# A change to a kernel

A Trainium2 kernel in raw Bass. Each change is traced through the code before it is run; then its result is given, and at the end why.

## The inputs

From the reference program:

~~~python
kernel_name = 'mk_seq_preln_d2_jaxref_r8_1d98d2'
~~~

The reference program's inputs, by name, type and shape:

~~~text
L0_attn_hidden_states: float32 [2, 512, 256]
L0_attn_w_qkv: float32 [256, 8192]
L0_attn_w_z: float32 [256, 4096]
L0_attn_w_b: float32 [256, 32]
L0_attn_w_a: float32 [256, 32]
L0_attn_w_out: float32 [4096, 256]
L0_attn_conv_w: float32 [8192, 4]
L0_attn_dt_bias: float32 [32]
L0_attn_A_log: float32 [32]
L0_attn_norm_weight: float32 [128]
L0_ffn_classifier_w: float32 [12, 256]
L0_ffn_e_score_correction_bias: float32 [12]
L0_ffn_gate_w: float32 [8, 128, 256]
L0_ffn_up_w: float32 [8, 128, 256]
L0_ffn_down_w: float32 [8, 256, 128]
L1_attn_w_attn: float32 [256, 768]
L1_attn_w_proj: float32 [256, 256]
L1_ffn_gate_w: float32 [16, 256]
L1_ffn_w1: float32 [16, 176, 256]
L1_ffn_w2: float32 [16, 256, 176]
L1_ffn_w3: float32 [16, 176, 256]
L1_ffn_sw1: float32 [352, 256]
L1_ffn_sw2: float32 [256, 352]
L1_ffn_sw3: float32 [352, 256]
~~~

## The kernel

This version passes the check below. Parts that the changes do not touch are left out, as marked.

~~~python
from contextlib import ExitStack
import concourse.bass as bass
import numpy as np
from concourse import mybir
ALU = mybir.AluOpType
ACT = mybir.ActivationFunctionType
F32 = mybir.dt.float32
F32R = mybir.dt.float32r
BF16 = mybir.dt.bfloat16
U32 = mybir.dt.uint32
AX_X = mybir.AxisListType.X
P = 128
B, S, D = 2, 512, 256
KT = D // P
CH = S // P
NT = B * CH
# ... lines 17 to 26 left out
HALF = P // 2
MERGE = (16, 32, 64)
MASKS = len(MERGE) - 1
KEPT = (1, 0, 2, 3)
NORM_EPS = 1e-6
# ... lines 32 to 44 stand in the diff
    c[:, C_IDENT:C_IDENT + P] = np.eye(P)
    c[:, C_LE:C_LE + P] = r[:, None] <= r[None, :]
    c[:, C_GT:C_GT + P] = r[:, None] > r[None, :]
    c[:, C_ONES:C_ONES + P] = 1.0
    order = np.concatenate([np.arange(32 * q, 32 * q + 32) for q in KEPT])
    for l, s in enumerate(MERGE[:MASKS]):
        col = np.arange(HALF)
        at = order if l == 0 else 2 * (r // s) * s
        c[:, C_LEVEL + l * HALF:C_LEVEL + (l + 1) * HALF] = (at[:, None] // s) == 2 * (col[None, :] // s)
# ... lines 54 to 59 stand in the diff
    v = ap.unsqueeze(axis)
    shape = list(v.shape)
    shape[axis] = n
    return v.broadcast_to(shape)
class Core:
    def __init__(self, nc, ctx):
        self.nc, self.ctx = nc, ctx
        self.x = self.sb("x", [P, NT, D])
        self.xn = self.sb("xn", [P, NT, D])
        self.xnT = self.sb("xnT", [P, KT, NT * P])
        self.cst = self.sb("cst", [P, C_COLS])
        self.stats = self.sb("stats", [P, NT, 6])
        self.mv = self.sb("mv", [P, NT, 2])
# ... lines 73 to 79 stand in the diff
        self.norms = 0
        self.router0, self.bias0 = self.sb("router0", [P, KT, MOE0.E]), self.sb("bias0", [P, MOE0.E])
        self.s_gates, self.s_router0 = (ctx.enter_context(nc.semaphore(f"in_{n}")) for n in ("gates", "router0"))
    def sb(self, name, shape, dt=F32):
# ... lines 84 to 91 stand in the diff
        r = k.norms
        k.norms += 1
        block = ctx.enter_context(nc.Block())
        if load:
            x_dram, cst_dram, w_ab_dram, dt_bias_dram, a_log_dram, router_dram, bias_dram = load
# ... lines 97 to 106 left out
        def _(dve):
            if load:
# ... lines 109 to 111 left out
            for n in range(NT):
                dve.wait_ge(stat, NT * r + n + 1)
                dve.bn_aggr(k.mv[:, n, :], k.stats[:, n, :]).then_inc(mvs, 1)
            dve.wait_ge(mvs, NT * (r + 1))
# ... lines 116 to 122 stand in the diff
                dve.tensor_copy(k.xnT[:, 0, q * 512:(q + 1) * 512],
                                ps[2 * q][:, :, :].rearrange("p a b -> p (a b)")).then_inc(taken, 1)
        @block.gpsimd
# ... lines 126 to 134 stand in the diff
        def _(pe):
            for q in range(2):
# ... lines 137 to 143 stand in the diff
        def _(act):
            for q in range(2):
                act.wait_ge(turned, 4 * r + 2 * q + 2)
                act.activation(k.xnT[:, 1, q * 512:(q + 1) * 512],
                               ps[2 * q + 1][:, :, :].rearrange("p a b -> p (a b)"), ACT.Copy).then_inc(taken, 1)
def phase_gates(k, sc):
    nc = k.nc
    N = NT * HV
    with ExitStack() as ctx:
        def sb(name, shape):
            return ctx.enter_context(nc.sbuf_tensor(f"gt_{name}", shape, F32))
        def sem(name):
            return ctx.enter_context(nc.semaphore(f"gt_{name}"))
# ... lines 157 to 163 left out
        proj, chain, g_ready, cum, exps, ea_ready, e_ready, absd, bneg, eb_ready = (
            sem(n) for n in ("proj", "chain", "g_ready", "cum", "exps", "ea_ready", "e_ready",
# ... lines 166 to 194 left out
        def _(dve):
            done = [0]
            def link(ins):
                done[0] += 1
                ins.then_inc(chain, 1)
                dve.wait_ge(chain, done[0])
# ... lines 201 to 248 left out
BLK = 16
# ... lines 250 to 272 left out
        self.ps = 1 - self.s
        self.pi = 0 if kind == "pro" else i if s == 0 else i + 1
def phase_delta(k, sc, w_head_dram, w_out_dram, norm_w_dram):
    nc = k.nc
    with ExitStack() as ctx:
        def sb(name, shape, dt=F32):
            return ctx.enter_context(nc.sbuf_tensor(f"dr_{name}", shape, dt))
        def bank(name, shape):
            return ctx.enter_context(nc.psum_tensor(f"dr_{name}", shape, F32))
        def sem(name):
            return ctx.enter_context(nc.semaphore(f"dr_{name}"))
# ... lines 284 to 308 left out
        X = sb("X", [P, NU, HALF])
# ... lines 310 to 322 left out
        o, osq, core, cT = (k.xn[:, 2 * n:2 * n + 2].rearrange("p n d -> p (n d)").rearrange("p (u d) -> p u d", u=U)
                            for n in range(4))
# ... lines 325 to 341 left out
        s_D, s_dl, s_O, s_o, s_ss, s_fac, s_core, s_pool_f = (
            sem(n) for n in ("D", "dl", "O", "o", "ss", "fac", "core", "pool_f"))
# ... lines 344 to 347 left out
        s_nw, s_zero = sem("nw"), sem("zero")
# ... lines 349 to 355 left out
        def use(at, name, before=0):
# ... lines 357 to 362 left out
        def on_bank(at, name, before=0):
# ... lines 364 to 391 left out
        def taken(eng, at, names, before=0):
# ... lines 393 to 412 left out
        def half(h):
# ... lines 414 to 418 left out
        def _(sp):
# ... lines 420 to 427 left out
            sp.wait_ge(s_zero, N_ZERO)
# ... lines 429 to 445 left out
            def gath(at):
# ... lines 447 to 449 left out
                for j in range(NB):
                    rows = slice(j * BLK, (j + 1) * BLK)
                    sp.dma_start(blocks[0][j].rearrange("u r j -> r u j"),
                                 nl[rows, :, kept(j):kept(j) + BLK]).then_inc(s_blocks, 16)
# ... lines 454 to 462 left out
            def scatx(at):
                sp.wait_ge(s_x, count(16 * (at.PH + 1)))
                for j in range(0, NB, 2):
                    rows, cols = slice(kept(j), kept(j) + BLK), slice(j * BLK, (j + 1) * BLK)
                    sp.dma_start(X16[rows, :, cols], blocks[1][j].rearrange("u r j -> r u j")).then_inc(s_X, 16)
            def scaty(at):
                sp.wait_ge(s_y, count(16 * (at.PH + 1)))
                for j in range(NB):
                    rows = slice(j * BLK, (j + 1) * BLK)
# ... lines 472 to 476 left out
        def _(pool):
            pool.memset(raw[0][:, 0:TAPS - 1], 0.0).then_inc(s_zero, 1)
            pool.memset(raw[1][:, 0:TAPS - 1], 0.0).then_inc(s_zero, 1)
            pool.memset(c_rqa[:], 1.0 / (DH * DH)).then_inc(s_zero, 1)
            pool.memset(c_rqh[:], DH ** -0.5).then_inc(s_zero, 1)
            pool.memset(c_eps[:], NORM_EPS).then_inc(s_zero, 1)
            pool.memset(X16[:], 0.0).then_inc(s_zero, 1)
            pool.memset(X[:], 0.0).then_inc(s_zero, 1)
            pool.memset(X64[:], 0.0).then_inc(s_zero, 1)
            pool.memset(V[0][:], 0.0).then_inc(s_zero, 1)
            pool.memset(V[1][:], 0.0).then_inc(s_zero, 1)
            pool.memset(none[:], 0.0).then_inc(s_zero, 1)
            pool.memset(T[:], 0.0).then_inc(s_zero, 1)
            pool.wait_ge(s_zero, N_ZERO - 1)
            pool.memset(T[:, 0::BLK + 1], 1.0).then_inc(s_zero, 1)
            pool.wait_ge(s_zero, N_ZERO)
# ... lines 493 to 560 left out
        def _(act):
            act.wait_ge(s_zero, 2)
# ... lines 563 to 580 left out
            def keys_r(at, b):
                ps, free = filled(act, at, f"keys{b}")
                act.activation(ktok[at.ps][:, :, b, :], ps[:], ACT.Copy).then_inc(free, 1)
            junk = tmp[0][:].rearrange("p (c d) -> p c d", c=CH)
            def summing(at, name):
# ... lines 586 to 588 left out
                wait(act, s_ssq, SUMS * at.PH + sum(CH - (stem(n) == "qsq") for n in before))
# ... lines 590 to 614 left out
            def turned(at):
                act.wait_ge(s_lane, NLANE * (at.PH + 1))
                act.wait_ge(s_yz, at.PH + 1)
                act.activation(TT[:].rearrange("p (j i) -> p j i", j=BLK), T[:].rearrange("p (i j) -> p j i", j=BLK),
                               ACT.Copy).then_inc(s_TT, 1)
            def m_last(at, h):
                act.wait_ge(s_Vp[h], 3 * at.H + 3)
                act.activation(V[h][0:HALF], pairs(h, HALF)[0:HALF, :, 0], ACT.Copy).then_inc(s_V[h], 1)
            def a_last(at, h):
                act.wait_ge(s_Yp[h], 3 * at.H + 3)
                act.activation(Y[at.s][0:HALF, half(h), HALF:], pairs(h, HALF)[0:HALF, :, 0],
                               ACT.Copy).then_inc(s_merged[h], 1)
# ... lines 627 to 629 left out
            def a_mid(at, h):
# ... lines 631 to 633 left out
                act.activation(Y[at.s][64:96, half(h), 96:], ps[32:64, :, 1], ACT.Copy).then_inc(s_merged[h], 1)
# ... lines 635 to 646 left out
            def dl_(at, c):
# ... lines 648 to 651 left out
                act.activation(dl[:], pA[:], ACT.Copy).then_inc(s_dl, 1)
# ... lines 653 to 669 left out
        def _(dve):
# ... lines 671 to 773 left out
            def m(at, lh):
# ... lines 775 to 779 left out
                rows = slice(0, HALF if l else P)
# ... lines 781 to 791 left out
            def xa(at, h):
                dve.wait_ge(s_merged[h], 3 * at.H + 1)
                dve.transpose(X[0:32, half(h), 0:32], Y[at.s][0:32, half(h), 0:32])
                dve.transpose(X[32:64, half(h), 32:64], Y[at.s][64:96, half(h), 64:96]).then_inc(s_xa[h], 1)
            def xb(at, h):
# ... lines 797 to 799 left out
                dve.transpose(X64[0:32, half(h), 0:32], Y[at.s][0:32, half(h), 32:64]).then_inc(s_xb[h], 1)
# ... lines 801 to 851 left out
        def _(pe):
# ... lines 853 to 916 left out
            def v(at, lh):
# ... lines 918 to 921 left out
                else:
                    pe.wait_ge(s_Y, 16 * NB * (at.H + 1))
                    if isinstance(at.H, int):
                        pe.wait_ge(s_zero, N_ZERO)
                rows = slice(0, HALF if l else P)
# ... lines 927 to 931 left out
            def y(at, lh):
# ... lines 933 to 939 left out
                left, rows = (X16, X, X64)[l], slice(0, HALF if l else P)
# ... lines 941 to 982 left out
            def update(at, c):
# ... lines 984 to 986 left out
                taken(pe, at, [f"keys{b}" for b in range(B)], 1)
# ... lines 988 to 997 left out
            def project(at, c):
                s = at.s
                ps = fill(at, f"project{c}")
                if on_bank(at, f"core{c}")[0] != on_bank(at, f"project{c}")[0]:
                    taken(pe, at, [f"core{c}"])
# ... lines 1003 to 1011 left out
class Moe:
    def __init__(self, tag, routed, zero, parts, inter, chunks, scale):
        self.tag = tag
        self.routed, self.zero = routed, zero
        self.E = routed + zero
        self.shared = parts
        self.NE = routed + parts
        self.chunks, self.ic = chunks, inter // chunks
        self.inter, self.scale = inter, scale
# ... lines 1021 to 1027 stand in the diff
    NI = QS * m.chunks
    ND = NT // 2
    with ExitStack() as ctx:
        def sb(name, shape, dt=F32):
            return ctx.enter_context(nc.sbuf_tensor(f"{m.tag}_{name}", shape, dt))
        def bank(name, shape):
            return ctx.enter_context(nc.psum_tensor(f"{m.tag}_{name}", shape, F32))
        def sem(name):
            return ctx.enter_context(nc.semaphore(f"{m.tag}_{name}"))
# ... lines 1037 to 1041 left out
        lg, ex, pr, bi, one, hot = (sb(n, [P, NT, m.E]) for n in ("lg", "ex", "pr", "bi", "one", "hot"))
        v8, i8f = sb("v8", [P, NT, 8]), sb("i8f", [P, NT, 8])
        i8 = sb("i8", [P, NT, 8], U32)
# ... lines 1045 to 1050 left out
        pd = [bank(f"pd{i}", [P, 2, D]) for i in range(2)]
        logits, shifted, exped, chain, s_gu, s_sil, s_h, s_col, s_down, s_add = (
            sem(n) for n in ("logits", "shifted", "exped", "chain", "gu", "sil", "h", "col",
# ... lines 1054 to 1062 left out
        def _(sp):
# ... lines 1064 to 1066 left out
            with sp.Fori(0, PAIRS - 1) as i:
                for s in range(2):
                    nxt, done = sp.snap(2 * i + (s + 2)), sp.snap(ND * (2 * i + s + 1))
                    src = w_dram[bass.ds(nxt, 1)].rearrange("e p n -> (e p) n")
# ... lines 1071 to 1112 left out
        def _(act):
            act.wait_ge(shifted, 1)
            act.activation(ex[:], lg[:], ACT.Exp).then_inc(exped, 1)
# ... lines 1116 to 1122 left out
        def _(dve):
            done = [0]
            def link(ins):
                done[0] += 1
                ins.then_inc(chain, 1)
                dve.wait_ge(chain, done[0])
# ... lines 1129 to 1134 left out
            link(dve.tensor_tensor(pr[:], ex[:], over(rinv[:], 2, m.E), ALU.mult))
# ... lines 1136 to 1141 left out
            for n in range(NT):
                ins = dve.max_index(i8[:, n, :], v8[:, n, :], pick[:, n, :])
            link(ins)
            link(dve.tensor_copy(i8f[:], i8[:]))
            iota = over(k.c(C_IOTA, m.E), 1, NT)
            link(dve.tensor_tensor(hot[:], iota, over(i8f[:, :, 0], 2, m.E), ALU.is_equal))
            for t in range(1, TOP):
# ... lines 1149 to 1152 left out
            if m.zero:
                link(dve.tensor_reduce(wz[:], wt[:, m.routed:m.E].rearrange("p e n -> p n e"), AX_X, ALU.add))
                for n in range(NT):
                    ins = dve.scalar_tensor_tensor(k.x[:, n, :], k.xn[:, n, :], wz[:, n:n + 1], k.x[:, n, :],
                                                   ALU.mult, ALU.add)
                link(ins)
            def body(e, i, s):
                dve.tensor_copy(wcol[s][:], wt[:, bass.ds(e, 1)].rearrange("p e n -> p (e n)")).then_inc(s_col, 1)
# ... lines 1161 to 1173 left out
                    ins.then_inc(s_add, 1)
            experts(dve, body)
# ... lines 1176 to 1195 stand in the diff
    GROUP = 2
    NGRP = NT // GROUP
    with ExitStack() as ctx:
        def sb(name, shape, dt=F32):
            return ctx.enter_context(nc.sbuf_tensor(f"so_{name}", shape, dt))
        def bank(name, shape):
            return ctx.enter_context(nc.psum_tensor(f"so_{name}", shape, F32))
        def sem(name):
            return ctx.enter_context(nc.semaphore(f"so_{name}"))
        mx, sm, rinv = sb("mx", [P, NT]), sb("sm", [P, NT]), sb("rinv", [P, NT])
        lg, exs, pr = (sb(n, [P, NT, E]) for n in ("lg", "exs", "pr"))
        v8, i8 = sb("v8", [P, NT, 8]), sb("i8", [P, NT, 8], U32)
        i2 = sb("i2", [P, NT, TOP])
        hot = sb("hot", [P, NT, TOP, E])
# ... lines 1210 to 1214 left out
        spots = sb("spots", [P, NT, TOP, E])
        pos_f = sb("pos_f", [P, NT, TOP])
        pos = sb("pos", [P, NT, TOP], U32)
# ... lines 1218 to 1224 stand in the diff
        h = [sb(f"h{i}", [P, m.inter]) for i in range(2)]
        hT = [sb(f"hT{i}", [P, m.chunks, P]) for i in range(2)]
        ps_gu = [bank(f"gup{i}", [P, 512]) for i in range(2)]
        ps_h = [bank(f"ht{i}", [P, 512]) for i in range(2)]
# ... lines 1229 to 1242 stand in the diff
        @block.sync
        def _(sp):
            for g in range(len(FETCH) - 1):
                if g == 0:
# ... lines 1247 to 1255 stand in the diff
                sp.dma_start(rows[:, GROUP * g:GROUP * (g + 1)], k.x[:, GROUP * g:GROUP * (g + 1)]).then_inc(s_stored, 16)
            sp.wait_ge(s_stored, 16 * NGRP)
        @block.gpsimd
        def _(pool):
            pool.wait_ge(ex.s_clear, 16)
# ... lines 1261 to 1273 stand in the diff
                j = ORDER1[t][2]
                g = max(i for i in range(len(FETCH) - 1) if FETCH[i] <= j)
                if j == FETCH[g]:
                    pe.wait_ge(s_xs[g], 16)
                if j >= 2:
                    pe.wait_ge(s_xT, j - 1)
                for kt in range(KT):
                    mm = pe.transpose(ps_x[j % 2][:, kt * P:(kt + 1) * P], xt[:, j, kt * P:(kt + 1) * P], k.c(C_IDENT))
                mm.then_inc(s_xt, 1)
            def gate_up(t, e):
                if t >= 2:
                    pe.wait_ge(s_h, t - 1)
                if routed(t):
                    pe.wait_ge(s_xT, ORDER1[t][2] + 1)
                n = ORDER1[t][2]
                for kt in range(KT):
                    x = xT[n % 2][:, kt, :] if routed(t) else k.xnT[:, kt, n * P:(n + 1) * P]
# ... lines 1291 to 1300 left out
            def down(t, e):
                pe.wait_ge(s_hT, t + 1)
                if t >= 2:
                    pe.wait_ge(s_out, t - 1)
                for c in range(m.chunks):
                    mm = pe.matmul(ps_y[t % 2][:, 0:D], hT[t % 2][0:m.ic, c, :], expert(e, m.ic, KT * GU + c * D, D),
                                   start=(c == 0), stop=(c == m.chunks - 1))
                mm.then_inc(s_y, 1)
            def expert(e, rows, start, n):
                return ex.w[0:rows, bass.ds(e, 1), start:start + n].rearrange("p e n -> p (e n)")
            def number(t):
                kind, part, j = ORDER1[t]
# ... lines 1313 to 1317 left out
            pe.wait_ge(ex.s_router, 16)
            for n in range(NT):
                for kt in range(KT):
                    mm = pe.matmul(lg_ps[:, n, :], k.xnT[:, kt, n * P:(n + 1) * P], ex.router[:, kt, :],
                                   start=(kt == 0), stop=(kt == KT - 1))
            mm.then_inc(s_logits, 1)
            pe.wait_ge(ex.s_shared, 16 * m.shared)
            pe.wait_ge(ex.s_routed, 16 * m.routed)
# ... lines 1326 to 1345 left out
        def _(act):
            act.wait_ge(s_shift, 1)
            act.activation(exs[:], lg[:], ACT.Exp).then_inc(s_exp, 1)
            def take_x(t):
                j = ORDER1[t][2]
                act.wait_ge(s_xt, j + 1)
                if j >= 2:
                    act.wait_ge(s_gu, t - 1)
                act.activation(xT[j % 2][:].rearrange("p k n -> p (k n)"), ps_x[j % 2][:, 0:D], ACT.Copy).then_inc(s_xT, 1)
# ... lines 1355 to 1358 left out
                act.activation(sil[t % 2][:], ps_gu[t % 2][:, 0:m.inter], ACT.Silu).then_inc(s_sil, 1)
            for t in range(NTILES):
# ... lines 1361 to 1366 stand in the diff
            def link(ins):
                done[0] += 1
                ins.then_inc(chain, 1)
                dve.wait_ge(chain, done[0])
# ... lines 1371 to 1375 left out
            def take_h(t):
# ... lines 1377 to 1379 left out
                dve.tensor_copy(hT[t % 2][0:m.ic].rearrange("p c n -> p (c n)"), ps_h[t % 2][0:m.ic, 0:HB]).then_inc(s_hT, 1)
            def take_y(t):
# ... lines 1382 to 1394 stand in the diff
            dve.tensor_tensor(lg[:], lg_ps, over(mx[:], 2, E), ALU.subtract).then_inc(s_shift, 1)
            dve.wait_ge(s_exp, 1)
# ... lines 1397 to 1400 left out
                ins = dve.max(v8[:, n, :], pr[:, n, :])
            link(ins)
# ... lines 1403 to 1408 stand in the diff
            link(ins)
            dve.tensor_tensor(both[:, 0:NT, :], hot[:, :, 0, :], hot[:, :, 1, :], ALU.add).then_inc(s_hot, 1)
            dve.wait_ge(s_rank, 1)
            link(dve.scalar_tensor_tensor(over_j[:], over(rank_ps[:, NT, :], 2, NT), 1.0 / P,
                                          over(k.c(C_IOTA, NT), 1, E), ALU.mult, ALU.is_gt))
# ... lines 1414 to 1416 left out
            link(dve.scalar_tensor_tensor(spot[:], over(first[:], 1, NT), float(P), rank_ps[:, 0:NT, :], ALU.mult, ALU.add))
            for t in range(TOP):
# ... lines 1419 to 1421 left out
            dve.tensor_scalar(pos[:], pos_f[:], -1.0, None, ALU.add).then_inc(s_pos, 1)
            link(dve.tensor_tensor(last[:], first[:], need[:], ALU.add))
            link(dve.tensor_tensor(past[:], over(last[:], 1, TILES), over(k.c(C_IOTA, TILES), 2, E), ALU.is_le))
# ... lines 1425 to 1430 stand in the diff
                    take_y(t - 2)
                if 0 <= t - 1 < NTILES:
# ... lines 1433 to 1439 stand in the diff
                                                   ALU.mult, ALU.add)
                    if t + 1 < TOP:
                        link(ins)
                if (n + 1) % GROUP == 0:
                    ins.then_inc(s_sum, 1)
# ... lines 1445 to 1447 left out
SLOT = P // QUAD
# ... lines 1449 to 1453 left out
AW_COLS = QK_COLS + KT * D
# ... lines 1455 to 1460 left out
    order = [("v", j, 0) for j in range(NT // 2)]
# ... lines 1462 to 1491 left out
class AttnIn:
    def __init__(self, k, ctx):
        nc = k.nc
        self.w, self.wp, self.mask = (ctx.enter_context(nc.sbuf_tensor(f"at_{n}", shape, F32)) for n, shape in
                                      (("w", [P, AW_COLS]), ("wp", [P, KT, D]), ("mask", [P, S + 1])))
        self.s_w, self.s_wp, self.s_mask = (ctx.enter_context(nc.semaphore(f"at_{n}")) for n in ("w", "wp", "mask"))
def phase_attn(k, ain, ex, moe_dram, router_dram):
    nc = k.nc
    NPT = 12
    with ExitStack() as ctx:
        def sb(name, shape, dt=F32):
            return ctx.enter_context(nc.sbuf_tensor(f"at_{name}", shape, dt))
        def bank(name, shape):
            return ctx.enter_context(nc.psum_tensor(f"at_{name}", shape, F32))
        def sem(name):
            return ctx.enter_context(nc.semaphore(f"at_{name}"))
        w, wp, mask, s_w, s_wp, s_mask = ain.w, ain.wp, ain.mask, ain.s_w, ain.s_wp, ain.s_mask
        qT = [sb(f"qT{i}", [P, NT * P]) for i in range(2)]
        kT = [sb(f"kT{i}", [P, NT * P]) for i in range(2)]
        qA = [sb(f"qA{i}", [P, S]) for i in range(2)]
        mx = [sb(f"mx{i}", [P, CH, P]) for i in range(2)]
        va = sb("va", [P, NT, AH, SLOT])
        pT = [sb(f"pT{i}", [P, S]) for i in range(NPT)]
# ... lines 1515 to 1521 stand in the diff
        (s_zero, s_score, s_max, s_wt, s_exp, s_sel, s_pv, s_yu, s_ri) = (
            sem(n) for n in ("zero", "score", "max", "wt", "exp", "sel", "pv", "yu", "ri"))
# ... lines 1524 to 1538 left out
        block = ctx.enter_context(nc.Block())
        @block.sync
        def _(sp):
# ... lines 1542 to 1552 stand in the diff
            pool.wait_ge(s_zero, 3)
            pool.memset(va[:, :, :, AD:AD + 1], 1.0).then_inc(s_zero, 1)
            def select(g, i):
# ... lines 1556 to 1558 left out
                pool.affine_select(blk, blk, [[1, P]], ALU.is_ge, 0.0, base=0,
# ... lines 1560 to 1563 left out
        def _(pe):
# ... lines 1565 to 1578 left out
            def v(j, _):
# ... lines 1580 to 1582 left out
                for t in range(2):
                    n = 2 * j + t
                    for kt in range(KT):
                        mm = pe.matmul(ps[:, t * D:(t + 1) * D], k.xnT[:, kt, n * P:(n + 1) * P],
                                       w[:, QK_COLS + kt * D:QK_COLS + (kt + 1) * D], start=(kt == 0),
# ... lines 1588 to 1597 left out
            def score(g, i):
# ... lines 1599 to 1604 left out
                rows = slice(SLOT * r, SLOT * (r + 1))
                t0 = b * S + qt * P
                pe.matmul(ps[:, 0:(qt + 1) * P], qT[Q % 2][rows, t0:t0 + P],
                          kT[Q % 2][rows, b * S:b * S + (qt + 1) * P], start=True, stop=True).then_inc(s_score, 1)
            def weight(g, i):
# ... lines 1610 to 1613 left out
                rows = slice(SLOT * r, SLOT * (r + 1))
                t0 = b * S + kb * P
                pe.matmul(ps[:, 0:S - kb * P], kT[Q % 2][rows, t0:t0 + P], qA[g % 2][rows, kb * P:],
                          start=True, stop=True).then_inc(s_wt, 1)
            def pv(g, i):
# ... lines 1619 to 1621 left out
                if i == 0:
                    if g:
                        pe.wait_ge(s_yu, g)
                    else:
                        for j in range(NT // 2):
                            used(pe, "v", j, 0)
                        pe.wait_ge(s_zero, 4)
                pe.wait_ge(s_sel, u + 1)
                rows = slice(SLOT * r, SLOT * (r + 1))
                pe.matmul(ps_y[rows, kb * P:], va[:, b * CH + kb, QUAD * Q + r, :], pT[u % NPT][:, 0:S - kb * P],
# ... lines 1632 to 1650 left out
            def project(b, j):
                pe.wait_ge(s_wp, 16)
                for kt in range(KT):
                    used(pe, "yt", b, kt)
                ps = bank_free("pr", b, j)
# ... lines 1656 to 1662 stand in the diff
                      "yt": y_turn, "pr": project}
            for kind, a, b in ATTN_ORDER:
                stages[kind](a, b)
        @block.scalar
        def _(act):
            def v_take(j, _):
                if j == 0:
                    act.wait_ge(s_zero, 4)
                ps, taken = filled(act, "v", j, 0)
                act.activation(va[:, 2 * j:2 * j + 2, :, 0:AD].rearrange("p n h d -> p (n h) d"),
                               ps[:].rearrange("p (h d) -> p h d", d=AD), ACT.Copy).then_inc(taken, 1)
            def q_take(which, at):
                Q, b = at
                ps, taken = filled(act, "proj", which, at)
# ... lines 1677 to 1680 left out
                act.activation(qT[Q % 2][:, b * S:(b + 1) * S], ps[:], ACT.Copy, scale=AD ** -0.5).then_inc(taken, 1)
            def exp(g, i):
# ... lines 1683 to 1687 left out
                act.activation(pT[u % NPT][:, 0:S - kb * P], unit_bank("w", g, i)[:, 0:S - kb * P],
                               ACT.Exp).then_inc(s_exp, 1)
            def y_take(g):
                act.wait_ge(s_pv, NUNIT * (g + 1))
                if g >= 2:
                    act.wait_ge(s_full, MISC["yb", g - 2, 0] + 1)
# ... lines 1694 to 1700 stand in the diff
                if kind == "proj" and a == "q":
                    q_take(a, b)
# ... lines 1703 to 1709 left out
        def _(dve):
            def k_take(which, at):
                Q, b = at
                ps, taken = filled(dve, "proj", which, at)
# ... lines 1714 to 1717 left out
                dve.tensor_scalar(kT[Q % 2][:, b * S:(b + 1) * S], ps[:], mask[:, S:S + 1], None,
                                  ALU.add).then_inc(taken, 1)
            def maxi(g, i):
# ... lines 1721 to 1727 left out
                dve.tensor_tensor_reduce(ps, ps, mask[:, S - n:S], 1.0, NEG, ALU.add, ALU.max,
                                         mx[g % 2][:, qt, at:at + 1]).then_inc(s_max, 1)
            def shift(g, _):
                Q, b = GROUPS[g]
                ps, taken = filled(dve, "mt", g, 0)
                if g >= 2:
                    dve.wait_ge(s_wt, NUNIT * (g - 1))
                dve.tensor_tensor(qA[g % 2][:], ps[:], qT[Q % 2][:, b * S:(b + 1) * S], ALU.add).then_inc(taken, 1)
            def normalise(g, _):
                Q, b = GROUPS[g]
                bank, taken = filled(dve, "yb", g, 0)
# ... lines 1739 to 1741 left out
                dve.tensor_tensor(y[:, b * CH:(b + 1) * CH, QUAD * AD * Q:QUAD * AD * (Q + 1)].rearrange(
                    "p c (r d) -> p c r d", r=QUAD), ps[:, :, :, 0:AD], over(ri[g % 2][:], 3, AD),
                    ALU.mult).then_inc(taken, 1)
            def add(b, j):
                ps, taken = filled(dve, "pr", b, j)
                n0 = b * CH + 2 * j
                dve.tensor_tensor(k.x[:, n0:n0 + 2, :], ps[:].rearrange("p (n d) -> p n d", d=D),
                                  k.x[:, n0:n0 + 2, :], ALU.add).then_inc(taken, 1)
            dve.wait_ge(s_mask, 16)
            dve.wait_ge(s_zero, 4)
# ... lines 1752 to 1762 left out
def build(nc, d, out_dram):
    with ExitStack() as ctx:
        k = Core(nc, ctx)
        with nc.sbuf_tensor("sc", [P, HK, NKIND, CH * U], F32) as sc:
            with nc.sbuf_tensor("w_ab", [P, KT, 2 * HV], F32) as k.w_ab, nc.sbuf_tensor("dtb", [P, HV], F32) as k.dtb, \
                    nc.sbuf_tensor("alog", [P, HV], F32) as k.alog:
                phase_norm(k, "n0", tuple(d[n] for n in ("in_x", "in_cst", "in_w_ab", "in_dt_bias", "in_a_log",
# ... lines 1770 to 1773 left out
        def load_attn(sp):
            sp.dma_start(ain.w[:], d["in_attn"]).then_inc(ain.s_w, 16)
            sp.dma_start(ain.mask[:], d["in_mask"]).then_inc(ain.s_mask, 16)
            sp.dma_start(ain.wp[:], d["in_proj"].rearrange("(k p) n -> p k n", p=P)).then_inc(ain.s_wp, 16)
        phase_norm(k, "n1")
        phase_moe(k, MOE0, d["in_moe0"], load_attn)
# ... lines 1780 to 1786 stand in the diff
    cst, neg = constants()
    KD = HK * DH
# ... lines 1789 to 1792 left out
    for h in range(HK):
# ... lines 1794 to 1796 left out
        w = np.concatenate([wqkv[:, :, q], wqkv[:, :, kk], wqkv[:, :, v], wz[:, :, zc]], axis=2)
        w = w.transpose(1, 0, 2).reshape(P, KT * WCOLS)
        taps = np.concatenate([cw[q], cw[kk], cw[v]]).reshape(NTILE, P, TAPS).transpose(1, 0, 2).reshape(P, NTILE * TAPS)
        heads.append(np.concatenate([w, taps], axis=1))
    def pack_moe(m, gate, up, down):
# ... lines 1802 to 1804 left out
        dn = np.zeros((n, P, m.chunks, D), np.float32)
        dn[:, 0:m.ic] = down.transpose(0, 2, 1).reshape(n, m.chunks, m.ic, D).transpose(0, 2, 1, 3)
        return np.concatenate([g, u, dn.reshape(n, P, m.chunks * D)], axis=2)
    def pack_rows(m, gate, up, down):
        n = gate.shape[0]
        gu = np.concatenate([gate, up], axis=1).transpose(0, 2, 1).reshape(n, KT, P, 2 * m.inter)
        dn = np.zeros((n, P, m.chunks, D), np.float32)
        dn[:, 0:m.ic] = down.transpose(0, 2, 1).reshape(n, m.chunks, m.ic, D).transpose(0, 2, 1, 3)
        return np.concatenate([gu.transpose(0, 2, 1, 3).reshape(n, P, KT * 2 * m.inter), dn.reshape(n, P, m.chunks * D)],
                              axis=2)
    sw1, sw3 = (a[f"L1_ffn_{n}"].reshape(MOE1.shared, MOE1.inter, D) for n in ("sw1", "sw3"))
    sw2 = a["L1_ffn_sw2"].reshape(D, MOE1.shared, MOE1.inter).transpose(1, 0, 2)
    wa = a["L1_attn_w_attn"].reshape(KT, P, 3, NQ, QUAD, AD)
    qk = np.zeros((P, NQ, 2, KT, QUAD, SLOT), np.float32)
    qk[:, :, :, :, :, 0:AD] = wa[:, :, 0:2].transpose(1, 3, 2, 0, 4, 5)
    wv = wa[:, :, 2].transpose(1, 0, 2, 3, 4).reshape(P, KT * D)
    w_attn = np.concatenate([qk.reshape(P, QK_COLS), wv], axis=1)
    mask = np.zeros((P, S + 1), np.float32)
    mask[:, S - P:S] = neg.T
    mask[MROW::SLOT, S] = -1.0
    moe1 = pack_rows(MOE1, np.concatenate([a["L1_ffn_w1"], sw1]), np.concatenate([a["L1_ffn_w3"], sw3]),
                    np.concatenate([a["L1_ffn_w2"], sw2]))
# ... lines 1827 to 1856 left out
~~~

## The check

Each version is built for the chip and then run in the instruction-level simulator with its race detector on. The run must end, and the outputs must be finite and agree with the reference within bounds. A version can fail by a data race, a semaphore race, a deadlock, NaN or inf, wrong values, a read of memory that it has not written, or a refusal by the build. The simulator fills memory that was never written with NaN and refuses most reads of bytes that still belong to an earlier tile. The race detector takes semaphore waits and drains, with what follows from them, as order. Queue order serves between TensorE's matmuls and transposes, except in the row-tile case below; on another engine it does not order a compute instruction's write after an earlier compute instruction's read, whatever the distance. It also counts as data races, when nothing orders them, two engines on one PSUM bank and 32-partition quadrant, reads included; two matmuls from different row tiles of one tiling mode into one bank and quadrant; and two Pool instructions in which different Q7 cores both read or both write the same 16 partitions, the cores being counted from each operand's start partition. A wait on an engine's compute instruction covers its earlier compute instructions. Most reads of SBUF or PSUM bytes last written under another tensor's name are refused, padding included.

## Change 1, to the kernel above

~~~diff
--- before.py
+++ after.py
@@ -32,13 +32,16 @@
 G_, BETA, EGC, ESFX, ETOT = range(5)
 NKIND = 5
 NEG = -1e30
+TOP = 2
 C_IDENT, C_LE, C_GT, C_ONES = 0, P, 2 * P, 3 * P
 C_LEVEL = 4 * P
 C_IOTA = C_LEVEL + MASKS * HALF
 MAXE = 32
 C_IDP = C_IOTA + MAXE
 C_GTP = C_IDP + P
-C_COLS = C_GTP + P
+C_TOKEN = C_GTP + P
+C_SPARE = C_TOKEN + NT
+C_COLS = C_SPARE + 1
 def constants():
     r = np.arange(P)
     c = np.zeros((P, C_COLS), np.float32)
@@ -54,6 +57,8 @@
     c[:, C_IDP:C_IDP + P] = c[:, C_IDENT:C_IDENT + P][:, order]
     c[:, C_GTP:C_GTP + P] = c[:, C_GT:C_GT + P][:, order]
     c[:, C_IOTA:C_IOTA + MAXE] = np.arange(MAXE)
+    c[:, C_TOKEN:C_SPARE] = r[:, None] + P * np.arange(NT)
+    c[:, C_SPARE] = TOP * NT * P + r
     neg = np.where(r[:, None] > r[None, :], np.float32(NEG), np.float32(0.0))
     return c, neg
 def over(ap, axis, n):
@@ -73,7 +78,6 @@
         self.rstd = self.sb("rstd", [P, NT])
         self.ln_in = self.sb("ln_in", [P, NT])
         self.mhalf = self.sb("mhalf", [P, 32])
-        self.half = self.sb("half", [P, 32])
         self.minus = self.sb("minus", [P, 32])
         self.norm_sems = [ctx.enter_context(nc.semaphore(f"norm_{n}")) for n in
                           ("loaded", "const", "stat", "mvs", "eps_in", "rstd", "normed", "turned", "taken")]
@@ -84,8 +88,9 @@
         return self.ctx.enter_context(self.nc.sbuf_tensor(name, shape, dt))
     def c(self, start, n=P):
         return self.cst[:, start:start + n]
-def phase_norm(k, tag, load=None):
+def phase_norm(k, tag, load=None, rows=None):
     nc = k.nc
+    xn = k.xn if rows is None else rows
     with ExitStack() as ctx:
         ps = [ctx.enter_context(nc.psum_tensor(f"{tag}_ps{i}", [P, 4, P], F32)) for i in range(4)]
         loaded, const, stat, mvs, eps_in, rstd, normed, turned, taken = k.norm_sems
@@ -116,7 +121,7 @@
             dve.tensor_scalar(k.ln_in[:], k.mv[:, :, 1], LN_EPS, None, ALU.add).then_inc(eps_in, 1)
             dve.wait_ge(rstd, r + 1)
             for n in range(NT):
-                dve.tensor_scalar(k.xn[:, n, :], k.x[:, n, :], k.mv[:, n, 0:1], k.rstd[:, n:n + 1],
+                dve.tensor_scalar(xn[:, n, 0:D], k.x[:, n, :], k.mv[:, n, 0:1], k.rstd[:, n:n + 1],
                                   ALU.subtract, ALU.mult).then_inc(normed, 1)
             for q in range(2):
                 dve.wait_ge(turned, 4 * r + 2 * q + 1)
@@ -126,9 +131,8 @@
         def _(pool):
             if load:
                 pool.memset(k.mhalf[:], -0.5).then_inc(const, 1)
-                pool.memset(k.half[:], 0.5).then_inc(const, 1)
                 pool.memset(k.minus[:], -1.0).then_inc(const, 1)
-                pool.wait_ge(const, 3)
+                pool.wait_ge(const, 2)
             pool.wait_ge(eps_in, r + 1)
             pool.tensor_tensor(k.rstd[:], k.ln_in[:], k.mhalf[:, 0:NT], ALU.pow).then_inc(rstd, 1)
         @block.tensor
@@ -137,7 +141,7 @@
                 pe.wait_ge(normed, NT * r + 4 * q + 4)
                 for kt in range(KT):
                     for n in range(4):
-                        mm = pe.transpose(ps[2 * q + kt][:, n, :], k.xn[:, 4 * q + n, kt * P:(kt + 1) * P],
+                        mm = pe.transpose(ps[2 * q + kt][:, n, :], xn[:, 4 * q + n, kt * P:(kt + 1) * P],
                                           k.c(C_IDENT))
                     mm.then_inc(turned, 1)
         @block.scalar
@@ -1021,7 +1025,6 @@
         self.wrow = 2 * KT * inter + chunks * D
 MOE0 = Moe("m0", routed=8, zero=4, parts=0, inter=128, chunks=1, scale=1.5)
 MOE1 = Moe("m1", routed=16, zero=0, parts=2, inter=176, chunks=2, scale=1.0)
-TOP = 2
 def phase_moe(k, m, w_dram, ahead):
     nc = k.nc
     QS = 2
@@ -1176,20 +1179,25 @@
 TILES = B * S * TOP // P + MOE1.routed - 1
 EXPERT_LOADS = [MOE1.routed + i for i in range(MOE1.shared)] + list(range(MOE1.routed))
 FETCH = (0, 1, 3, 7, 15, 23, TILES)
-ORDER1 = [("s", 0, n) for n in range(NT)] + [("r", 0, j) for j in range(TILES)] + [("s", 1, n) for n in range(NT)]
+AHEAD = NT // 2
+ORDER1 = [("s", 0, n) for n in range(NT)] + [("s", 1, n) for n in range(AHEAD)]
+ORDER1 += [("r", 0, j) for j in range(TILES)] + [("s", 1, n) for n in range(AHEAD, NT)]
+ROW = D + 2
+NOBODY = 100.0
 NTILES = len(ORDER1)
 class Experts:
     def __init__(self, k):
         nc = k.nc
         self.w = k.sb("ex_w", [P, MOE1.NE, MOE1.wrow])
         self.router = k.sb("ex_router", [P, KT, MOE1.E])
-        self.zero = k.sb("ex_zero", [P, D])
+        self.rows = k.sb("ex_rows", [P, NT, ROW])
+        self.zero = k.sb("ex_zero", [P, ROW])
         self.s_router, self.s_shared, self.s_routed, self.s_zero, self.s_clear = (
             k.ctx.enter_context(nc.semaphore(f"ex_{n}")) for n in ("router", "shared", "routed", "zero", "clear"))
-        self.xs = nc.dram_tensor("dr_sorted_x", [TILES * P, D], F32).ap()
-        self.ys = nc.dram_tensor("dr_sorted_y", [TILES * P, D], F32).ap()
+        self.xs = nc.dram_tensor("dr_sorted_x", [TILES * P, ROW], F32).ap()
+        self.ys = nc.dram_tensor("dr_token_y", [TOP * NT * P + NT * P + P, D], F32).ap()
         self.xs_rows = self.xs.rearrange("(j p) d -> p j d", p=P)
-        self.ys_rows = self.ys.rearrange("(j p) d -> p j d", p=P)
+        self.ys_rows = self.ys[0:TOP * NT * P].rearrange("(t n p) d -> p n t d", t=TOP, p=P)
 def phase_sorted(k, m, ex, out_dram):
     nc = k.nc
     E, GU, HB = m.E, 2 * m.inter, m.chunks * P
@@ -1218,7 +1226,8 @@
         last = sb("last", [P, E])
         past, who = sb("past", [P, TILES, E]), sb("who", [P, TILES])
         which = sb("which", [P, TILES], U32)
-        xt = sb("xt", [P, TILES, D])
+        xt = sb("xt", [P, TILES, ROW])
+        second, dest = sb("second", [P, TILES]), sb("dest", [P, TILES], U32)
         got = sb("got", [P, NT, TOP, D])
         xT = [sb(f"xT{i}", [P, KT, P]) for i in range(2)]
         sil = [sb(f"sil{i}", [P, m.inter]) for i in range(2)]
@@ -1229,14 +1238,14 @@
         ps_y = [bank(f"yp{i}", [P, 512]) for i in range(2)]
         ps_x = [bank(f"xp{i}", [P, 512]) for i in range(2)]
         (s_logits, s_shift, s_exp, s_hot, s_rank, s_pos, s_which, s_put, s_gu, s_sil, s_h, s_turn, s_hT, s_y, s_out,
-         s_xt, s_xT, s_yd, s_sum, s_stored, chain) = (
+         s_xt, s_xT, s_dest, s_yd, s_sum, s_stored, chain) = (
             sem(n) for n in ("logits", "shift", "exp", "hot", "rank", "pos", "which", "put", "gu", "sil", "h", "turn",
-                             "hT", "y", "out", "xt", "xT", "yd", "sum", "stored", "chain"))
+                             "hT", "y", "out", "xt", "xT", "dest", "yd", "sum", "stored", "chain"))
         s_xs = [sem(f"xs{g}") for g in range(len(FETCH) - 1)]
         s_got = [sem(f"got{g}") for g in range(NGRP)]
         lg_ps = ps_x[0][:, 0:NT * E].rearrange("p (n e) -> p n e", e=E)
         rank_ps = ps_x[1][:, 0:(NT + 1) * E].rearrange("p (n e) -> p n e", e=E)
-        R0 = NT
+        R0 = NT + AHEAD
         def routed(t):
             return ORDER1[t][0] == "r"
         block = ctx.enter_context(nc.Block())
@@ -1247,9 +1256,10 @@
                     sp.wait_ge(s_put, 16 * NT * TOP)
                 a, b = FETCH[g], FETCH[g + 1]
                 sp.dma_start(xt[:, a:b], ex.xs_rows[:, a:b]).then_inc(s_xs[g], 16)
-            for j in range(TILES):
-                sp.wait_ge(s_out, R0 + j + 1)
-                sp.dma_start(ex.ys_rows[:, j], xt[:, j]).then_inc(s_yd, 16)
+            sp.wait_ge(s_yd, 16 * TILES)
+            for g in range(NGRP):
+                sp.dma_start(got[:, GROUP * g:GROUP * (g + 1), 0, :],
+                             ex.ys_rows[:, GROUP * g:GROUP * (g + 1), 0, :]).then_inc(s_got[g], 16)
             rows = out_dram.rearrange("b (c p) d -> p (b c) d", p=P)
             for g in range(NGRP):
                 sp.wait_ge(s_sum, g + 1)
@@ -1261,13 +1271,13 @@
             pool.wait_ge(s_pos, 1)
             for n in range(NT):
                 for t in range(TOP):
-                    pool.indirect_dma_start(ex.xs, bass.IndirectOffsetOnAxis(ap=pos[:, n, t:t + 1], axis=0), k.xn[:, n, :],
-                                            None).then_inc(s_put, 16)
-            pool.wait_ge(s_yd, 16 * TILES)
-            for n in range(NT):
-                for t in range(TOP):
-                    pool.indirect_dma_start(got[:, n, t, :], None, ex.ys,
-                                            bass.IndirectOffsetOnAxis(ap=pos[:, n, t:t + 1], axis=0)).then_inc(s_got[n // GROUP], 16)
+                    pool.indirect_dma_start(ex.xs, bass.IndirectOffsetOnAxis(ap=pos[:, n, t:t + 1], axis=0),
+                                            ex.rows[:, n, :], None).then_inc(s_put, 16)
+            pool.wait_ge(s_dest, 1)
+            for j in range(TILES):
+                pool.wait_ge(s_out, R0 + j + 1)
+                pool.indirect_dma_start(ex.ys, bass.IndirectOffsetOnAxis(ap=dest[:, j:j + 1], axis=0), xt[:, j, 0:D],
+                                        None).then_inc(s_yd, 16)
         @block.tensor
         def _(pe):
             def turn_x(t):
@@ -1361,6 +1371,10 @@
                 silu(t)
                 if t + 1 < NTILES and routed(t + 1):
                     take_x(t + 1)
+            act.wait_ge(s_yd, 16 * TILES)
+            for g in range(NGRP):
+                act.dma_start(got[:, GROUP * g:GROUP * (g + 1), 1, :],
+                              ex.ys_rows[:, GROUP * g:GROUP * (g + 1), 1, :]).then_inc(s_got[g], 16)
         @block.vector
         def _(dve):
             done = [0]
@@ -1382,13 +1396,20 @@
                 kind, part, n = ORDER1[t]
                 dve.wait_ge(s_y, t + 1)
                 if kind == "r":
-                    dve.tensor_copy(xt[:, n, :], ps_y[t % 2][:, 0:D]).then_inc(s_out, 1)
+                    dve.tensor_copy(xt[:, n, 0:D], ps_y[t % 2][:, 0:D]).then_inc(s_out, 1)
                 else:
                     if part:
                         dve.wait_ge(s_out, n + 1)
                     dve.tensor_tensor(k.x[:, n, :], ps_y[t % 2][:, 0:D], k.x[:, n, :], ALU.add).then_inc(s_out, 1)
             iota = k.c(C_IOTA, E)
+            def destinations():
+                for g in range(len(FETCH) - 1):
+                    dve.wait_ge(s_xs[g], 16)
+                link(dve.tensor_tensor(second[:], xt[:, :, D + 1], who[:], ALU.not_equal))
+                dve.scalar_tensor_tensor(dest[:], second[:], float(NT * P), xt[:, :, D], ALU.mult,
+                                         ALU.add).then_inc(s_dest, 1)
             link(dve.memset(both[:, NT, :], 0.0))
+            link(dve.tensor_copy(ex.rows[:, :, D], k.c(C_TOKEN, NT)))
             link(dve.tensor_tensor(below[:], over(iota, 1, E), over(iota, 2, E), ALU.is_lt))
             dve.wait_ge(s_logits, 1)
             link(dve.tensor_reduce(mx[:], lg_ps, AX_X, ALU.max))
@@ -1403,6 +1424,7 @@
             for n in range(NT):
                 ins = dve.max_index(i8[:, n, :], v8[:, n, :], pr[:, n, :])
             link(ins)
+            dve.tensor_copy(ex.rows[:, :, D + 1], i8[:, :, 0])
             link(dve.tensor_copy(i2[:], i8[:, :, 0:TOP]))
             for t in range(TOP):
                 ins = dve.tensor_tensor(hot[:, :, t, :], over(iota, 1, NT), over(i2[:, :, t], 2, E), ALU.is_equal)
@@ -1425,6 +1447,8 @@
             link(dve.tensor_reduce(who[:], past[:], AX_X, ALU.add))
             dve.tensor_scalar(which[:], who[:], float(m.routed - 1), None, ALU.min).then_inc(s_which, 1)
             for t in range(NTILES + 2):
+                if t == R0 + 2:
+                    destinations()
                 if t < NTILES:
                     times(t)
                 if t >= 2:
@@ -1433,7 +1457,7 @@
                     take_h(t - 1)
             for n in range(NT):
                 if n % GROUP == 0:
-                    dve.wait_ge(s_got[n // GROUP], 16 * GROUP * TOP)
+                    dve.wait_ge(s_got[n // GROUP], 16 * TOP)
                     dve.wait_ge(s_out, NTILES)
                 for t in range(TOP):
                     ins = dve.scalar_tensor_tensor(k.x[:, n, :], got[:, n, t, :], v8[:, n, t:t + 1], k.x[:, n, :],
@@ -1515,7 +1539,7 @@
         yu = [sb(f"yu{i}", [P, S]) for i in range(2)]
         ri = [sb(f"ri{i}", [P, CH, QUAD]) for i in range(2)]
         y = k.xn
-        yT = sb("yT", [P, KT, NT * P])
+        yT = qT
         ps_u = [bank(f"u{i}", [P, S]) for i in range(RING)]
         ps_y = bank("acc_y", [P, S])
         ps_m = [bank(f"m{i}", [P, S]) for i in range(2)]
@@ -1542,11 +1566,13 @@
             sp.dma_start(ex.router[:], router_dram.rearrange("(k p) e -> p k e", p=P)).then_inc(ex.s_router, 16)
             for e in EXPERT_LOADS:
                 sp.dma_start(ex.w[:, e], moe_dram[e]).then_inc(ex.s_shared if e >= MOE1.routed else ex.s_routed, 16)
-            sp.wait_ge(ex.s_zero, 1)
+            sp.wait_ge(ex.s_zero, 3)
             sp.dma_start(ex.xs_rows, over(ex.zero[:], 1, TILES)).then_inc(ex.s_clear, 16)
         @block.gpsimd
         def _(pool):
-            pool.memset(ex.zero[:], 0.0).then_inc(ex.s_zero, 1)
+            pool.memset(ex.zero[:, 0:D], 0.0).then_inc(ex.s_zero, 1)
+            pool.memset(ex.zero[:, D + 1:], NOBODY).then_inc(ex.s_zero, 1)
+            pool.tensor_copy(ex.zero[:, D:D + 1], k.c(C_SPARE, 1)).then_inc(ex.s_zero, 1)
             for i in range(2):
                 pool.memset(mx[i][:], 0.0).then_inc(s_zero, 1)
             pool.memset(va[:], 0.0).then_inc(s_zero, 1)
@@ -1656,7 +1682,7 @@
                 for t in range(2):
                     n = b * CH + 2 * j + t
                     for kt in range(KT):
-                        mm = pe.matmul(ps[:, t * D:(t + 1) * D], yT[:, kt, n * P:(n + 1) * P], wp[:, kt, :],
+                        mm = pe.matmul(ps[:, t * D:(t + 1) * D], yT[kt][:, n * P:(n + 1) * P], wp[:, kt, :],
                                        start=(kt == 0), stop=(kt == KT - 1))
                 mm.then_inc(s_full, 1)
             stages = {"v": v, "proj": proj, "s": score, "w": weight, "pv": pv, "mt": max_turn, "yb": y_back,
@@ -1694,7 +1720,7 @@
                 act.activation(yu[g % 2][:], ps_y[:], ACT.Copy).then_inc(s_yu, 1)
             def yt_take(b, kt):
                 ps, taken = filled(act, "yt", b, kt)
-                act.activation(yT[:, kt, b * S:(b + 1) * S], ps[:], ACT.Copy).then_inc(taken, 1)
+                act.activation(yT[kt][:, b * S:(b + 1) * S], ps[:], ACT.Copy).then_inc(taken, 1)
             for kind, a, b in ATTN_ORDER:
                 if kind == "v":
                     v_take(a, b)
@@ -1780,7 +1806,7 @@
         phase_norm(k, "n2")
         ex = Experts(k)
         phase_attn(k, ain, ex, d["in_moe1"], d["in_router1"])
-        phase_norm(k, "n3")
+        phase_norm(k, "n3", rows=ex.rows)
         phase_sorted(k, MOE1, ex, out_dram)
 def layout(inputs):
     a = {n: np.asarray(v) for n, v in inputs.items()}
~~~

### Trace

1. The hunks in order.
- Constants: `TOP` moves up; `cst` gains `C_TOKEN` (8 columns, token id p + 128n) and `C_SPARE` (2048 + p).
- `k.half` and its memset go; `const` wait 3 → 2.
- `phase_norm` takes `rows`; n3 writes and transposes `ex.rows[:, n, 0:D]` instead of `k.xn`.
- `ORDER1` moves 4 shared tiles ahead; `R0` = 12; `ROW` = 258.
- `ex.rows` is new; `ex.zero`, `xs` and `xt` widen to 258; `ys` has 2048 + 1024 + 128 = 3200 rows.
- New `second`, `dest` (U32), `s_dest`.
- SP: the store of `xt` goes; SP and ACT load `got` after `s_yd`.
- Pool scatters `ex.rows` into `xs`, then `xt[:, j, 0:D]` into `ys` by `dest`.
- DVE: `destinations()`, two tag-column copies, `s_got` wait 64 → 32.
- Attention: `yT = qT`; `ex.zero` filled by three Pool instructions, `ex.s_zero` wait 3.

2. `const`: two memsets increment, the wait is 2. No printed line reads `k.half`; the left-out lines are not judged.

3. Who writes `ex.rows` before Pool reads it? Columns 0:256 come from phase n3 under the name `ex_rows`, and PE's transposes wait `normed` as before. Column 256 comes from `link(dve.tensor_copy(ex.rows[:, :, D], ...))`. Column 257 comes from an unlinked copy of `i8[:, :, 0]`, placed after `link(ins)` on `max_index`. The next instruction is linked and touches `i2` and `i8` only. Pool waits `s_pos`, raised by a later DVE instruction, and the check counts that wait as covering earlier ones. All 258 columns are written. Does phase_sorted still read `k.xn`, now holding attention's `y`? The one printed read was the replaced scatter; PE uses `k.xnT`.

4. `ex.zero`: columns 0:256, 257 and 256 are disjoint. The copy reads `cst` column `C_SPARE`; every operand starts at partition 0, so each Q7 core stays on its own 16 partitions. SP waits for all 3 increments. `xs` row j·128 + p then holds zeros, id 2048 + p, tag 100.

5. `dest` values. TILES = 16 + 15 = 31. A real row of tile j has tag = the token's first expert and `who[j]` = the tile's expert. First choice: `second` = 0, `dest` = token, 0..1023. Second choice: `second` = 1, `dest` = 1024 + token. `ys_rows` reads row t·1024 + n·128 + p, which matches `got[:, n, t]` and `v8[:, n, t]`. Padding: `who` is at most 16, never 100, so `dest` = 1024 + 2048 + p = 3072..3199, the last row of 3200. Within one scatter the 128 indices are unique. Every token has two placements, so rows 0..2047 are all written before `got` reads them. An fp32 result into a U32 tile is the form `pos` has; values below 2^24 are exact.

6. `destinations()` ordering. `who` was linked earlier. It waits all six `s_xs`, which depend on `s_put`, `s_pos` and `ex.s_clear`, all raised before the loop. It runs at t = 14, before `take_y(12)`, the first routed write into `xt`. It reads columns 256 and 257, and `take_y` writes 0:256, so the bytes are disjoint. `second` is linked before its read. No cycle: SP's fetches no longer wait on `s_out`.

7. New `ORDER1` indices. NTILES = 8 + 4 + 31 + 4 = 47. Tile j is t = 12 + j, and `s_out` reaches 13 + j after its `take_y`: j = 0 → 13, j = 15 → 28, j = 30 → 43, equal to `R0 + j + 1`. Shared part 1, n = 0 sits at t = 8 and waits `s_out` ≥ 1, which is part 0's add; n = 4 at t = 43 waits 5. `take_x` waits `s_gu` ≥ t − 1, so `gate_up(t − 2)` has read `xT[j % 2]`. `take_y` writing `xt[:, j]` follows `s_y`, which follows PE's transposes of it. With `turn_x(0)` now later, `ps_x[0]` and `ps_x[1]` are still protected by `s_xs`, downstream of `s_pos`. PE's loop and `number`, lines 1313–1345, are left out.

8. `got` loads. `s_yd` ends at 16 · 31 = 496, waited in full by SP and ACT. Each `s_got[g]` gets 16 from SP and 16 from ACT; DVE waits 32, the total, so no partial count meets it. The two DMAs write disjoint halves t = 0 and t = 1.

9. `yT = qT`. KT = 2 and `qT[kt]` is [128, 1024], the shape needed. `yt_take(b, kt)` overwrites `qT[kt][:, b·S:(b+1)·S]`, the region read by `score` (PE) and `shift` (DVE) of groups with that b and Q % 2 = kt. `y_turn(b, kt)` needs `normalise` of the groups covering 128 columns of `y`; with QUAD = 4 heads narrower than a slot, that spans several Q. A wait on `normalise` covers that group's earlier `shift`, and `filled` covers PE's earlier scores. Whether both turns stand after the last group of b, and after the last `q_take`, is decided by `ATTN_ORDER`, which is left out. No finding from printed lines.

10. The scatters into `ys`. Before the change each DMA wrote its own rows `ys_rows[:, j]`. Can two of the 31 scatters now write the same bytes? Step 5 gives every padding slot at partition p the row 3072 + p, whatever j. The 2048 placements fill 16 tiles' worth of the 31 · 128 = 3968 slots, so 1920 slots are padding. Over 128 spare rows that is 15 writes per row on average, so some row is written by at least 15 different DMAs for any routing; unused tail tiles write all 128.

11. What orders scatter j + 1 after scatter j? Pool's loop holds only `pool.wait_ge(s_out, R0 + j + 1)` and the initial `s_dest` wait. `s_out` comes from DVE's `take_y`, and DVE never waits on `s_yd`. The only `s_yd` waits are SP's and ACT's at 496, after everything. The Trainium skill, DMA: Bandwidth & Descriptors, states that two DMAs through the same engine or queue are not ordered, that an earlier one may not have finished writing when a later one completes, and that only the completion semaphore orders them. The check, as worded above, names queue order only between TensorE's matmuls and transposes. So two writes to DRAM rows 3072..3199 have no order between them. The rows are never read, so the outputs are unaffected, but the accesses are a write-write pair. The `xs` scatters differ: each `pos` is unique over all 16 DMAs.

12. Space. Per partition, `ex.rows` adds 8256 B and `xt`, `second`, `dest` about 500 B; attention drops `yT` (8192 B) and Core drops 128 B. Phase_sorted grows by about 8.6 KiB beside `ex.w`; the total cannot be formed from the printed lines.

13. Weighing. Counts, bounds and values close in steps 2–8. Possible but unseen: a build refusal for space in phase_sorted, and a hazard on `qT` from `ATTN_ORDER`, which would also be a race. Present on every schedule and every routing: the unordered scatters onto the spare rows, steps 10–11. The doubt is whether the race detector follows the destination rows of an indirect DMA; the Trainium skill does not say. The forecast is a data race on `dr_token_y`, at the second scatter that carries a padding slot on a shared partition.

Verdict before the run: it fails with a data race (chance of passing: 36 in 100).

### Result

The version failed with a data race.

~~~text
RaceCondition: Single-core race (core 0)
WRITE(dr_token_y) without proper synchronization with prior op WRITE(dr_token_y) that updates so_yd to 32, but this WRITE only waited on so_yd >= 0. Both are SDMA packets (numbered per (queue, engine) ring, over the whole run, in the order their producers registered them): prior is packet #17 on SWDGE queue 0 (qPoolDynamic) engine 14; current is packet #18 on SWDGE queue 0 (qPoolDynamic) engine 14: same ring (engine 14), but no packet from #17 up to (not including) #18 carries DMB or WB, and a bit on the later packet itself orders nothing before it. Remedy: DMB or WB on the earlier packet (or  [cut]
Prior Instruction I-10247 :  PL DMACopy out=[dt.float32@dr_token_y_set:[[256, 3200], [1, 256]]] in=[dt.float32@so_xt_set+258:[[7998, 128], [1, 256]], dt.uint32@so_dest_set+1:[[31, 128], [1, 1]], R[Pool_last_index_10245]] queue=qPoolDynamic mode=Copy oob_is_err=True cce_op=AluOpType.bypass single_packet=False ant_dge_precooked=False  update:S[so_yd]+=16
Current Instruction I-10251 :  PL DMACopy out=[dt.float32@dr_token_y_set:[[256, 3200], [1, 256]]] in=[dt.float32@so_xt_set+516:[[7998, 128], [1, 256]], dt.uint32@so_dest_set+2:[[31, 128], [1, 1]], R[Pool_last_index_10249]] queue=qPoolDynamic mode=Copy oob_is_err=True cce_op=AluOpType.bypass single_packet=False ant_dge_precooked=False  update:S[so_yd]+=16
~~~

## Trying a fix

Steps 10 and 11 found this fault. Prior I-10247 is scatter j = 1 (`so_xt_set+258`, `so_yd` to 32); current I-10251 is j = 2 (`+516`), which waited only for `so_yd >= 0`. The remedy text is cut. Repair: each scatter must await its predecessors' completion.

~~~diff
--- before.py
+++ after.py
@@ -1277,4 +1277,6 @@
             for j in range(TILES):
                 pool.wait_ge(s_out, R0 + j + 1)
+                if j:
+                    pool.wait_ge(s_yd, 16 * j)
                 pool.indirect_dma_start(ex.ys, bass.IndirectOffsetOnAxis(ap=dest[:, j:j + 1], axis=0), xt[:, j, 0:D],
                                         None).then_inc(s_yd, 16)
~~~

Before scatter j, 16 · j is everything the earlier scatters can add, so none of their writes to rows 3072 to 3199 is still open. No cycle arises, since `s_out` does not depend on `s_yd`, and the total stays 496. No tile or semaphore is added. Attention was likely simulated already without a fault on `qT`. What remains is a fault hidden behind this one, in the `got` loads or the final sums. Chance of passing: 88 in 100.

The patched version passed the check.

The pass confirms that waiting for the earlier scatters suffices for the check; the patched version was not run on a chip. The patch cures the fault for the check but adds more order than needed: scatters sharing no row now wait too, so their overlap is given up. Spare rows of each tile's own would need no wait. That `s_out` does not depend on `s_yd` rested partly on left-out lines of the engines' loops; the pass shows no deadlock.

## Why change 1 failed

The deciding rule comes from the Trainium skill, DMA: Bandwidth & Descriptors: sharing a queue or an engine does not order two DMAs' writes, and a wait for the first one's full completion count does. Before the change the stores into `ex.ys_rows[:, j]` needed no such wait, since their rows were disjoint. `ys_rows` now reads only rows 0..2047, so by the code a chip's outputs would not depend on which spare write lands (not run).

On a chip. Only the checker objects to this; by the code and the pages no harm to the result on a chip follows (not run).

The trace in hindsight. Steps 10–11 decided it.

Step 6 has two false phrases. "All raised before the loop": `s_put` rises as Pool's 16 scatters complete, unordered with the start of DVE's loop; the waits in `destinations()` supply the order. "SP's fetches no longer wait on `s_out`": the fetches waited on `s_put` before too; the removed stores waited on `s_out`.

Step 9's "QUAD = 4" is not printed; steps 2, 5, 7, 9 and 11 rested partly on left-out lines. Step 7's range is too wide: lines 1318–1325 are printed, and only 1313–1317 and 1326–1345 are left out. Step 12's "about 8.6 KiB" is slightly high as a net figure: 8256 + 496 + 8 (`ex.zero`) + 36 (`cst`) − 128 = 8668 B, about 8.5 KiB.

The build found space. The patched version still issues its 16 scatters into `xs` with no wait between them and passes, which fits a detector that follows the rows of an indirect DMA: those rows are disjoint. It also keeps `yT = qT`, so that reuse raised no race in the simulator.

To carry over. When several indirect scatters write one tensor, compute the destination row of padding slots as well as real ones, and check that rows are unique across the DMAs unless a completion-semaphore wait separates them.
